# A change to a kernel

A Trainium2 kernel in raw Bass. Each change is traced through the code before it is run; then its result is given, and at the end why.

## The inputs

From the reference program:

~~~python
kernel_name = 'mk_conv_preact_d2_conv_nchw512_9ce20b'
~~~

The reference program's inputs, by name, type and shape:

~~~text
x: float32 [8, 512, 128, 128]
L0_conv_Wa: float32 [64, 64]
L0_conv_ba: float32 [64]
L0_conv_Wb: float32 [64, 64]
L0_conv_bb: float32 [64]
L0_conv_Wv: float32 [64, 64]
L0_conv_bv: float32 [64]
L1_conv_bias: float32 [512]
L1_conv_up_filter: float32 [12]
L1_conv_down_filter: float32 [12]
~~~

## The kernel

This version passes the check below. Parts that the changes do not touch are left out, as marked.

~~~python
import concourse.bass as bass
from concourse import mybir
from contextlib import ExitStack
B, C, H, W = 8, 512, 128, 128
P = 128
HEAD = 64
HPU = P // HEAD
UNITS = B * C // P
CPB = C // P
GROUP = C // 32
NG = P // GROUP
EPS = 1e-5
WB = 4
NBLK = W // WB
BS = WB * H
RING = 4
XCH = 16
IMG = 8
NBAT = P // IMG
YRING = 4
# ... lines 21 to 24 left out
UP = 2 * H + 10
# ... lines 26 to 30 left out
DR = 5
SLOPE, CLAMP = 0.2, 256.0
# ... lines 33 to 40 stand in the diff
    x_ch = x.rearrange("b (u c) h w -> (b u) c (h w)", c=P)
    x_row = x.rearrange("b (u c) h w -> (b u) h c w", c=P)
    out_row = out.rearrange("b (u c) h w -> (b u) h c w", c=P)
    ctx = ExitStack()
    with ctx:
        def sb(name, shape, dt=fp32):
            return ctx.enter_context(nc.sbuf_tensor(name, shape, dt))
        def pb(name, shape, dt=fp32):
            return ctx.enter_context(nc.psum_tensor(name, shape, dt))
        def sem(name):
            return ctx.enter_context(nc.semaphore(name))
        xc = sb("xc", [P, H * W])
        xh = sb("xh", [P, P, W])
        xc_wh = xc[:, :].rearrange("c (h w) -> c w h", w=W)
        xh_wc = xh[:, :, :].rearrange("h c w -> h w c")
# ... lines 56 to 62 stand in the diff
        ba_diag = sb("ba_diag", [P, P])
        bb_col = sb("bb_col", [P, 1])
        bv_col = sb("bv_col", [P, 1])
        bv_row = sb("bv_row", [1, P])
        bv_row4 = sb("bv_row4", [1, WB, P], bf16)
# ... lines 68 to 82 left out
        wbs = sb("wbs", [P, P])
        wvs = sb("wvs", [P, P])
        wvh = sb("wvh", [P, P], bf16)
# ... lines 86 to 94 stand in the diff
        bexp = sb("bexp", [P, RING])
        alpha = sb("alpha", [P, RING])
        sblk = sb("sblk", [P, RING])
        srun = sb("srun", [P, 1])
        rsum = sb("rsum", [P, 1])
        mrun = sb("mrun", [P, P])
# ... lines 101 to 105 left out
        xb_ = [sb(f"xb{i}", [P, WB, P], bf16) for i in range(2)]
        ev_ = pe_
        tmax = [sb(f"tmax{i}", [P, WB, HPU], bf16) for i in range(2)]
        tspr = [sb(f"tspr{i}", [P, WB, HPU, HEAD], bf16) for i in range(2)]
        rinv = [sb(f"rinv{i}", [P, WB, HPU]) for i in range(2)]
        yr_2 = [t[0:RR, :, :].rearrange("p a b -> p (a b)").bitcast(fp16).rearrange("p (t u) -> p t u", t=2) for t in xb_]
# ... lines 112 to 117 stand in the diff
        nmr1 = sb("nmr1", [P, 2])
        xn = sb("xn", [P, IMG, W])
# ... lines 120 to 122 left out
        yb = sb("yb", [P, YRING, 2, UP])
        yc = sb("yc", [P, 2, 2, REM, IMG])
        yr = sb("yr", [RR, 2, UP])
        yrb = sb("yrb", [RR, 2, REM, IMG])
# ... lines 127 to 132 stand in the diff
        xlate_wc = xlate.rearrange("p c w -> p w c")
        xhb = [xn[:, i * WB:(i + 1) * WB, :] for i in range(2)]
# ... lines 135 to 138 left out
        tiny = ps[:, 5, :]
# ... lines 140 to 146 left out
        n0_ps = ps[:, 6, 0:3]
        n1_ps = ps[:, 6, UP:UP + 2]
        o_ps = ps[:, 7, :]
        last_ps = [o_ps, dz_ps[1]]
        zr_ps = dz_ps[0]
# ... lines 152 to 157 left out
        s_xc = [sem(f"xc_pieces_loaded_{i}") for i in range(2)]
# ... lines 159 to 165 left out
        s_small = sem("vector_small_steps")
# ... lines 167 to 196 left out
        s_zz = sem("z_in_psum")
        s_zn = sem("z_sums_inverted")
# ... lines 199 to 204 stand in the diff
        s_sq1 = sem("norm1_sqrt_ready")
        s_sm1 = sem("norm1_small_steps")
# ... lines 207 to 226 left out
        s_r1 = sem("norm1_scales_ready")
# ... lines 228 to 231 left out
        ZCREDIT = 4
# ... lines 233 to 239 left out
        XCREDIT = 2
        SCREDIT = 2
        GROUPS = NG
# ... lines 243 to 246 left out
        def wait_alone(eng, semaphore, value):
            eng.wait_ge(semaphore, value)
            eng.sem_inc(s_alone, 1)
        def steps(eng, n, unroll, step, tail=1, head=0):
# ... lines 251 to 258 left out
        def _(sp):
            def load_xc(u, piece, par):
                n = H * W // XCH
                sp.dma_start(xc[:, bass.ts(piece, n)], x_ch[u, :, bass.ts(piece, n)]).then_inc(s_xc[par], 16)
            def load_xh(u, j, par):
                sp.dma_start(xh[:, bass.ts(j, IMG), :], x_row[u, :, bass.ts(j, IMG), :]).then_inc(s_xh[par], 16)
            last = (NBAT - 1) * IMG
# ... lines 266 to 283 left out
            for h in range(HPU):
# ... lines 285 to 288 left out
                sp.dma_start(bb_col[d, :], bb_.rearrange("(n a) -> n a", a=1)).then_inc(s_par, 16)
                sp.dma_start(bv_col[d, :], bv.rearrange("(n a) -> n a", a=1)).then_inc(s_par, 16)
# ... lines 291 to 293 left out
            sp.wait_ge(s_cst, 1)
            low, high = slice(0, HEAD), slice(HEAD, P)
            for k in (low, high):
                sp.dma_start(up_a[k, :, :], up_2[low, :, 0:UH]).then_inc(s_pack, 16)
                sp.dma_start(up_b[k, :, :], up_2[high, :, H:UP]).then_inc(s_pack, 16)
# ... lines 299 to 304 left out
            def unit(u, more):
                if more:
                    wait_alone(sp, s_xv, NBLK * (u + 1))
                    for i in range(2):
                        load_xc(u + 1, i, i)
                def swap_rows(n, par, half, step):
                    i = slice(half * HALF, (half + 1) * HALF)
                    hi, lo = t1[high, par, 0, i, 0:2 * P], t1[low, par, 1, i, 0:2 * P]
                    to, source = ((swap_t1[half], hi), (hi, lo), (lo, swap_t1[half]))[step]
                    if step:
                        wait_alone(sp, s_swt[half], SWAP * n + 16 * step)
                    sp.dma_start(to, source).then_inc(s_swt[half], 16)
                def batch(j, par, before, after):
                    g = NBAT * u + j
                    n = NSWT * u + j
                    if before(1):
# ... lines 321 to 328 stand in the diff
                        wait_alone(sp, s_st[par], 16 * (NBAT // 2 * u + j // 2))
                        if more:
                            load_xh(u + 1, j - 2, par)
                    if after(1):
                        wait_alone(sp, s_th, IMG * (g + 1) + HALF)
                        swap_rows(n, 1 - par, 0, 0)
                    if after(1):
                        wait_alone(sp, s_t1, IMG * (g + 1) + HALF)
                        swap_rows(n, 1 - par, 0, 1)
                        swap_rows(n, 1 - par, 0, 2)
                    if before(1):
                        wait_alone(sp, s_o, 2 * g + OCREDIT)
                        sp.dma_start(out_row[u, :, bass.ts(j - 1, IMG), :], xh[:, bass.ts(j - 1, IMG), :]).then_inc(s_st[1 - par], 16)
                    if after(1):
                        wait_alone(sp, s_th, IMG * (g + 2))
                        swap_rows(n, 1 - par, 1, 0)
                def store_last(half):
                    c, stored = last_half[half]
                    wait_alone(sp, s_o, 2 * NBAT * (u + 1) - 1 + half + OCREDIT)
                    sp.dma_start(out_row[u, :, c, :], xh[:, c, :]).then_inc(stored, 16)
                steps(sp, NBAT, 2, batch, 2)
                wait_alone(sp, s_st[0], 16 * (NBAT // 2 * (u + 1)))
# ... lines 351 to 354 left out
                wait_alone(sp, s_st[1], 16 * (NBAT // 2 * (u + 1)))
                if more:
                    load_last(u + 1, 0)
                wait_alone(sp, s_sl, 16 * (u + 1))
# ... lines 359 to 364 left out
        def _(pool):
# ... lines 366 to 410 left out
            def add_z(u, k, par):
                wait_alone(pool, s_zs, NBLK * u + k + 1 + ZCREDIT)
                xv = xh_wc[:, bass.ts(k, WB), :]
                nc.gpsimd.tensor_tensor(xv, xv, zs_[par][:].rearrange("p w h m -> p w (h m)"), ALU.add).then_inc(s_x1, 1)
            pool.sem_inc(s_x1, XCREDIT)
            pool.sem_inc(s_yq, YRING // 2)
            def clip_image(g, i, par):
# ... lines 418 to 420 left out
                if i % 2:
                    wait_alone(pool, s_yc, IMG * g + i + 1)
                    nc.gpsimd.tensor_copy(yc[:, par, :, :, i - 1:i + 1].rearrange("p c q i -> p i c q"),
                                          yb[:, (i - 1) % YRING:i % YRING + 1, :, 2 * P:UP]).then_inc(s_yq, 1)
            def remainder_high(g, par):
                v = yr[:, par, :]
                wait_alone(pool, s_yl, g + 1)
                nc.gpsimd.tensor_scalar(v, v, CLAMP, -CLAMP, ALU.min, ALU.max).then_inc(s_yrc, 1)
                wait_alone(pool, s_yrc, 4 * g + 1)
                nc.gpsimd.tensor_copy(yr_2[par][:, 0, :], v[:, 0:2 * P]).then_inc(s_yrc, 1)
            def remainder_low(g, par):
# ... lines 432 to 435 left out
                nc.gpsimd.tensor_tensor(yrb[:, par, :, :], v[:, 2 * P:UP].unsqueeze(2).to_broadcast([RR, REM, IMG]),
                                        own[:].unsqueeze(1).to_broadcast([RR, REM, IMG]), ALU.mult).then_inc(s_yrc, 1)
            def norm_low(par, q):
                c = slice(q * IMG // 4, (q + 1) * IMG // 4)
                return nc.gpsimd.tensor_tensor(xn_2[:, par, 1, c, :], xn[:, c, :], xn_2[:, par, 0, c, :], ALU.subtract)
            def norm_low_half(g, par, h):
                wait_alone(pool, s_xnh, 2 * g + h + 1)
                wait_alone(pool, s_xs, 2 * g + h + 1)
                norm_low(par, 2 * h)
                norm_low(par, 2 * h + 1).then_inc(s_xn, 1)
# ... lines 446 to 448 left out
            def first_batches(u):
                g = NBAT * u + 1
                wait_alone(pool, s_r1, GROUPS * u + 1)
                wait_alone(pool, s_xn, 2 * g)
                for h in range(2):
# ... lines 454 to 462 stand in the diff
                    if i == IMG - 1 and after(1):
                        keep_rows(g + 1, 1 - par)
                    clip_image(g, i, par)
                    if i == 1:
                        remainder_high(g, par)
# ... lines 468 to 470 left out
                    if after(2) and i >= now:
# ... lines 472 to 475 left out
                        last = norm_low(par, 2 * h + q)
                        if not before(1):
                            last = norm_low(par, 2 * h + 1)
                        if q or not before(1):
                            last.then_inc(s_xn, 1)
            with pool.Fori(0, UNITS) as u:
                for i in range(2):
                    wait_alone(pool, s_xh[i], 16 * (NBAT // 2 - 1) * (u + 1))
# ... lines 484 to 489 left out
                    spread(u, par, par)
                with pool.Fori(1, NBLK // 2) as k:
# ... lines 492 to 499 stand in the diff
        def _(act):
            act.sem_inc(s_y, YCREDIT)
            act.sem_inc(s_al, ACREDIT)
            def sqrt0(n):
                act.wait_ge(s_var0, n + 1)
                act.activation(t0, v0, ACT.Sqrt, bias=eps).then_inc(s_sq0, 1)
            def gather_c(k, r):
                act.activation(xcb[r].rearrange("p (w h) -> p w h", w=WB), xc_wh[:, bass.ts(k, WB), :],
                               ACT.Copy).then_inc(s_xcb, 1)
            def gather_first(u, k):
                for q in range(2):
                    act.wait_ge(s_xc[q], 16 * XCH // 2 * (u + 1))
                gather_c(k, k)
            def exp_block(u, k, r):
                now, last = slice(r, r + 1), slice((r - 1) % RING, (r - 1) % RING + 1)
                act.wait_ge(s_nm, NBLK * u + k + 1)
                act.activation(alpha[:, now], nrun[:, last], ACT.Exp, scale=-1.0,
                               bias=nrun[:, now]).then_inc(s_al, 1)
                act.activation(pe_[r % 2][:, :], b_ps[r], ACT.Exp, bias=bexp[:, now],
                               accum_out=sblk[:, now]).then_inc(s_p, 1)
# ... lines 520 to 522 left out
            def unit(u, more):
# ... lines 524 to 555 left out
                def norm(j, gr, h):
                    c = slice(h * HALF, (h + 1) * HALF)
                    act.wait_ge(s_xn, 2 * (NBAT * u + j - 1) + h + 1)
                    act.activation(xn[:, c, :], xh[:, bass.ds(j * IMG + h * HALF, HALF), :], ACT.Identity,
                                   scale=r1[:, gr:gr + 1], bias=nmr1[:, gr:gr + 1]).then_inc(s_xs, 1)
                def xn_high(j, par, gr, h):
                    c = slice(h * HALF, (h + 1) * HALF)
                    act.activation(xn_2[:, par, 0, c, :], xh[:, bass.ds(j * IMG + h * HALF, HALF), :], ACT.Identity,
                                   scale=r1[:, gr:gr + 1], bias=nmr1[:, gr:gr + 1]).then_inc(s_xnh, 1)
                def down_high(g, p):
                    act.wait_ge(s_dz, PAIRS * g + p + 1 + ONE)
                    act.activation(z1[:, p // 2, 0, p % 2 * 2:p % 2 * 2 + 2, :, :].rearrange("p r c h -> p (r c h)"),
                                   dz_ps[p % 2], ACT.Copy).then_inc(s_zh, 1)
                def remainder_high(g, bank):
                    act.wait_ge(s_zrp, g + 1 + ONE)
                    act.activation(zr[:, 0, :], bank[0:RR, 0:H], ACT.Copy).then_inc(s_zrh, 1)
                def batch(j, par, before, after):
                    g = NBAT * u + j
                    c0 = (u % CPB) * P + j * IMG
                    for i in range(IMG):
# ... lines 576 to 581 left out
                        act.activation(yb[:, i % YRING, :, :], y_ps[i % 2], ACT.Identity, scale=UPGAIN * GAIN,
                                       bias=bias_b[:, bass.ds(c0 + i, 1)]).then_inc(s_y, 1)
                        if after(1) and late:
                            t1_high(g + 1, i, 1 - par, 6)
                        if i == 0:
                            act.wait_ge(s_yrp, g + 1)
                            act.activation(yr[:, par, :], o_ps[0:RR, 0:UP], ACT.Identity, scale=UPGAIN * GAIN,
                                           bias=bias_r[:, bass.ds((u % CPB) * NBAT + j, 1)]).then_inc(s_yr, 1)
                        if i == 1 and before(1):
                            down_high(g - 1, 3)
                            remainder_high(g - 1, o_ps)
# ... lines 593 to 599 stand in the diff
                        now = 4 if first else LAG
                        if i == now and after(2) and par == 0:
                            act.wait_ge(s_r1, GROUPS * u + j // 2 + 2)
                        if now <= i < now + 4 and after(2):
                            if (i - now) % 2:
                                xn_high(j + 2, par, 1, (i - now) // 2)
                            else:
                                norm(j + 2, 1, (i - now) // 2)
# ... lines 608 to 615 stand in the diff
                xn_high(1, 1, 0, 0)
                for i in range(IMG):
                    t1_high(NBAT * u, i, 0, i)
# ... lines 619 to 628 stand in the diff
            for k in range(RING):
                gather_first(0, k)
            for k in range(RING):
# ... lines 632 to 636 left out
        def _(dve):
            def c_stats(k):
                return nc.vector.bn_stats(stc[:, bass.ds(k, 1), :].rearrange("p a b -> p (a b)"), xc[:, bass.ts(k, 512)])
            dve.sem_inc(s_z1, DCREDIT)
            dve.sem_inc(s_o, OCREDIT)
            dve.sem_inc(s_zs, ZCREDIT)
            dve.sem_inc(s_zr, ONE)
            dve.sem_inc(s_ma, SCREDIT)
            dve.sem_inc(s_sm1, SMALL1)
            n_par = 4 + 6 * HPU + REM
            dve.wait_ge(s_par, 16 * n_par)
# ... lines 648 to 654 stand in the diff
            nc.vector.memset(xbart[:], 0.0)
            nc.vector.tensor_scalar(bias_b[:], bias_b[:], GAIN, None, ALU.mult)
            nc.vector.tensor_scalar(bias_r[:], bias_r[:], GAIN, None, ALU.mult)
            for w in range(WB):
# ... lines 659 to 662 left out
            for k in range(TAPS):
                dve.wait_ge(s_cst_dve, k + 1)
                nc.vector.scalar_tensor_tensor(up_t[:], yflat[:, k * UP:(k + 1) * UP], f_up[:, k:k + 1], up_t[:],
                                               ALU.mult, ALU.add)
                nc.vector.scalar_tensor_tensor(dn_t[:], tflat[:, k * DB:(k + 1) * DB], f_dn[:, k:k + 1], dn_t[:],
                                               ALU.mult, ALU.add)
                o = TAPS * DB + k * IMG * DR
                nc.vector.scalar_tensor_tensor(dn_r[:].rearrange("p i q -> p (i q)"), tflat[0:RR, o:o + IMG * DR],
                                               f_dn[0:RR, k:k + 1], dn_r[:].rearrange("p i q -> p (i q)"),
                                               ALU.mult, ALU.add).then_inc(s_cst_dve, 1)
# ... lines 673 to 688 left out
            for i in range(2):
                dve.wait_ge(s_xc[i], 16 * XCH // 2)
            with dve.Fori(0, NBLK) as k:
                c_stats(k)
            def link(ins, done):
# ... lines 694 to 700 stand in the diff
            def norm0_variance(n, done):
                dve.wait_ge(s_gn0p, n + 1)
                nc.vector.tensor_scalar(sc[:, 0:2], n0_ps[:, 0:2], -1.0, None, ALU.mult).then_inc(s_nm0, 1)
# ... lines 704 to 720 stand in the diff
                dve.wait_ge(s_m, bb + 1 + MCREDIT)
                dve.wait_ge(s_al, bb + 1 + ACREDIT)
                dve.wait_ge(s_ma, bb + SCREDIT)
                nc.vector.tensor_scalar(srun[:], srun[:], alpha[:, now], sblk[:, now], ALU.mult, ALU.add)
                nc.vector.scalar_tensor_tensor(mrun[:], mrun[:], alpha[:, now], m_ps[r % 2],
                                               ALU.mult, ALU.add).then_inc(s_ma, 1)
# ... lines 727 to 729 left out
            def max_block(u, k, r, before):
                bb = NBLK * u + k
                now, last = slice(r, r + 1), slice((r - 1) % RING, (r - 1) % RING + 1)
# ... lines 733 to 737 left out
                nc.vector.tensor_scalar(nrun[:, now], nblk[:, r % 2:r % 2 + 1], bbs[:, 0:1], nrun[:, last],
                                        ALU.subtract, ALU.min).then_inc(s_nblk, 1)
                dve.wait_ge(s_nblk, 2 * bb + 2)
                nc.vector.tensor_scalar(bexp[:, now], nrun[:, now], bbs[:, 0:1], None, ALU.add).then_inc(s_nm, 1)
                if before(1):
                    copy_t(bb - 1, (r - 1) % 2)
                if before(3):
# ... lines 745 to 753 stand in the diff
                base = N_NORM0 + N_SMALL * u
                def value_max(k, par):
# ... lines 756 to 761 left out
                steps(dve, NBLK, RING, max_b, head=RING)
# ... lines 763 to 769 left out
                nc.vector.tensor_scalar(xbar[:], mrun[:], rsum[:], None, ALU.mult).then_inc(s_xbar, 1)
                dve.wait_ge(s_xbp, u + 1)
                for h in range(HPU):
                    d = slice(h * HEAD, (h + 1) * HEAD)
                    last = nc.vector.tensor_scalar(xbart[d, d], tiny[d, d], r0[d, :], nmr0[d, :], ALU.mult, ALU.add)
                last.then_inc(s_xbt, 1)
                dve.wait_ge(s_gp, u + 1)
                nc.vector.tensor_tensor(gaug[:, :, 0:HEAD], tiny[:, P:2 * P].rearrange("p (h m) -> p h m", h=HPU),
                                        ba_diag[:].rearrange("p (h m) -> p h m", h=HPU), ALU.add).then_inc(s_g, 1)
                def norm_z(k, par):
                    bb = NBLK * u + k
                    dve.wait_ge(s_x1, bb + 1)
# ... lines 782 to 786 left out
                    nc.vector.tensor_tensor(zs_[par][:], zv, rinv[par][:].unsqueeze(3).to_broadcast([P, WB, HPU, HEAD]),
                                            ALU.mult).then_inc(s_zs, 1)
                def block_stats(k):
                    for gr, st in enumerate((stc, stg)):
                        last = nc.vector.bn_stats(st[:, bass.ds(k, 1), :].rearrange("p a b -> p (a b)"),
                                                  xh[:, gr * GROUP:(gr + 1) * GROUP, bass.ts(k, WB)])
                    return last
                def max_v(k, r, before, after):
                    par = r % 2
                    if before(1):
                        value_max(k, par)
                    if before(2):
# ... lines 799 to 840 stand in the diff
                        wait_alone(dve, s_sm1, e + 2)
                        nc.vector.tensor_scalar(v1[:, 1:2], nm1[:, 1, 0:1], nm1[:, 1, 0:1], nm1[:, 1, 1:2],
                                                       ALU.mult, ALU.add).then_inc(s_sm1, 1)
                    if step == 1:
                        wait_alone(dve, s_sm1, e + 3)
                        nc.vector.tensor_scalar(v1[:, 1:2], v1[:, 1:2], 0.0, -1.0, ALU.min, ALU.mult).then_inc(s_var1, 1)
                def next_scales(q):
                    e = SMALL1 * ((GROUPS - 1) * u + q)
                    dve.wait_ge(s_sq1, GROUPS * u + q + 1)
                    nc.vector.reciprocal(r1[:, 1:2], v1[:, 1:2]).then_inc(s_sm1, 1)
                    wait_alone(dve, s_sm1, e + 4)
                    nc.vector.tensor_tensor(nmr1[:, 1:2], nm1[:, 1, 0:1], r1[:, 1:2], ALU.mult).then_inc(s_sm1, 1)
                    wait_alone(dve, s_sm1, e + 5)
                    dve.sem_inc(s_r1, 1)
                def norm(h):
                    nc.vector.tensor_scalar(xn[:, h * HALF:(h + 1) * HALF, :], xh[:, h * HALF:(h + 1) * HALF, :], nm1[:, 0, 0:1],
                                            r1[:, 0:1], ALU.add, ALU.mult).then_inc(s_xs, 1)
                def norm_low(h):
                    dve.wait_ge(s_xnh, 2 * NBAT * u + h + 1)
                    dve.wait_ge(s_xs, 2 * NBAT * u + h + 1)
                    c = slice(h * HALF, (h + 1) * HALF)
                    nc.vector.tensor_tensor(xn_2[:, 0, 1, c, :], xn[:, c, :], xn_2[:, 0, 0, c, :],
                                            ALU.subtract).then_inc(s_xn, 1)
                def t1_low(g, i, par, bank, read=None):
                    dve.wait_ge(s_th, IMG * g + i + 1)
                    if read:
                        read()
                    nc.vector.tensor_tensor(t1[:, par, 1, i, :], ps[:, bank, 0:UP], t1[:, par, 0, i, :],
                                            ALU.subtract).then_inc(s_t1, 1)
# ... lines 870 to 875 left out
                    nc.vector.tensor_tensor(zr[:, 1, :], bank[0:RR, 0:H], zr[:, 0, :], ALU.subtract).then_inc(s_zr, 1)
                def add_out(g, j, half, bank):
# ... lines 878 to 886 stand in the diff
                    dve.wait_ge(s_yr, g + 1)
                    v = yr[:, par, :]
                    nc.vector.scalar_tensor_tensor(v, v, SLOPE, v, ALU.mult, ALU.max).then_inc(s_yl, 1)
                def batch(j, par, before, after):
                    g = NBAT * u + j
                    for i in range(IMG):
# ... lines 893 to 911 stand in the diff
                            down_low(g - 1, 3)
# ... lines 913 to 924 stand in the diff
                            group_stats(j // 2 + 2, i // 2 - 1 if first else (i + 1) // 3)
                        if group and i == 0:
# ... lines 927 to 943 stand in the diff
                    max_first(u + 1, 0)
                down_low(g, 3)
                remainder_low(g, zr_ps)
                if more:
                    max_first(u + 1, 1)
                for half in range(2):
                    add_out(g, NBAT - 1, half, last_ps[half])
                if more:
                    for k in range(2, RING):
# ... lines 953 to 957 left out
        def _(pe):
            def mm(o, l, r, start, stop=True, share=False):
                return nc.tensor.matmul(o, l, r, start=start, stop=stop, skip_group_check=share)
# ... lines 961 to 969 left out
            def keep_busy(n):
                for _ in range(n):
                    mm(ps[:, 7, 0:UP], up_2[:, 0, 0:P], up_2[:, 0, :], True)
            pe.sem_inc(s_zrp, ONE)
            pe.sem_inc(s_dz, ONE)
# ... lines 975 to 978 left out
            def norm0_bias(n):
                pe.wait_ge(s_nm0, n + 1)
                mm(n0_ps[:, 2:3], wb2[:], nm0, True).then_inc(s_bvp, 1)
# ... lines 982 to 984 left out
            def sum_block(bb, par):
# ... lines 986 to 988 left out
                for w in range(WB):
                    last = mm(m_ps[par], pt_[par][:, w * H:(w + 1) * H], xhb[par][:, w, :], w == 0, w == WB - 1)
                last.then_inc(s_m, 1)
            def attend_block(u, k, r, before, after):
# ... lines 993 to 998 left out
                for w in range(WB):
                    last = nc.tensor.transpose(pt_ps[par][:, w * H:(w + 1) * H], pe_[par][:, w * H:(w + 1) * H],
# ... lines 1001 to 1004 left out
            def unit(u, more):
                def v_t(k, par):
                    pe.wait_ge(s_xb, NBLK * u + k + 1)
                    mm(vt_ps[par], ones_row[:], bv_row4[:].rearrange("a w n -> a (w n)"), True)
                    for w in range(WB):
                        last = mm(vt_ps[par][:, w * P:(w + 1) * P], xb_[par][:, w, :], wvh[:], False, True,
# ... lines 1011 to 1015 left out
                def subtract_max(k, par):
                    pe.wait_ge(s_ts, NBLK * u + k + 1)
                    for w in range(WB):
                        last = mm(v_ps[par][:, w * H:(w + 1) * H],
                                  tspr[par][:, w, :, :].rearrange("p h m -> p (h m)"), nident[:], False,
                                  True, share=True)
                    last.then_inc(s_v, 1)
# ... lines 1023 to 1029 left out
                nc.tensor.transpose(tiny[:, 0:P], xbar[:], ident[:]).then_inc(s_xbp, 1)
                pe.wait_ge(s_xbt, u + 1)
                mm(tiny[:, P:2 * P], xbart[:], wa2[:], True).then_inc(s_gp, 1)
                def z(k, par):
                    pe.wait_ge(s_e, NBLK * u + k + 1)
                    pe.wait_ge(s_zs, NBLK * u + k - 2 + 1 + ZCREDIT)
                    for w in range(WB):
                        last = mm(z_ps[par][:, w, 0:HPU * (HEAD + 1)], ev_[par][:, w * H:(w + 1) * H],
                                  gaug[:].rearrange("p h m -> p (h m)"), True)
                    last.then_inc(s_zz, 1)
                def values(k, r, before, after):
# ... lines 1041 to 1046 left out
                        subtract_max(k, par)
                    if after(2):
# ... lines 1049 to 1057 stand in the diff
                        pe.wait_ge(s_xn, 2 * g + i // HALF + 1)
                    mm3(ps[:, i, 0:UP], xn_2[:, 0, 0, i, :], xn_2[:, 0, 1, i, :], up_2[:, 0, :], up_2[:, 1, :],
                        True).then_inc(s_s1, 1)
                def up_rows(g, i, par, first=None):
                    if i % HALF == 0:
                        pe.wait_ge(s_xn, 2 * g + i // HALF + 1)
                    if i:
                        pe.wait_ge(s_t1, IMG * g + i)
                    if first:
                        first()
                    mm3(s1_ps[:, 0:UP], xn_2[:, par, 0, i, :], xn_2[:, par, 1, i, :], up_2[:, 0, :], up_2[:, 1, :],
                        True).then_inc(s_s1, 1)
                def up_columns(g, i, par, swapped=None):
# ... lines 1071 to 1073 left out
                    for c in range(2):
                        v = slice(c * P, (c + 1) * P)
                        a, b = (t1[:, par, t, i, v] for t in range(2))
                        if swapped is None:
                            last = mm3(y_ps[i % 2][:, c, :], a, b, up_2[:, 0, :], up_2[:, 1, :], True)
                        else:
                            last = mm4(y_ps[i % 2][:, c, :], a, b, True)
                    last.then_inc(s_yp, 1)
# ... lines 1082 to 1084 left out
                def down_rows(g, i, par):
# ... lines 1086 to 1094 left out
                    if r:
                        pe.wait_ge(s_yrc, 4 * (g + 1))
                        for c in range(2):
# ... lines 1098 to 1100 left out
                            last = mm3(o, yr_2[par][:, 0, v], yr_2[par][:, 1, v], dr_2[:, 0, q, :], dr_2[:, 1, q, :], False)
                        last.then_inc(s_dz, 1)
# ... lines 1103 to 1116 left out
                def remainder_columns(g, par, bank):
                    pe.wait_ge(s_yq, PAIRS * (g + 1) + YRING // 2)
                    down(bank[0:RR, 0:H], yc[:, par, 0, :, :].rearrange("p q i -> p (q i)"),
# ... lines 1120 to 1128 stand in the diff
                        first = not before(1)
                        if first and i == 0:
                            pe.wait_ge(s_t1, IMG * g + 2)
                            up_columns(g, i, par)
                        if i == 0:
# ... lines 1134 to 1141 stand in the diff
                            down_rows(g, i - LAG, par)
                        elif before(1):
# ... lines 1144 to 1147 left out
                        if before(1):
# ... lines 1149 to 1151 left out
                            if i in (2, 4):
                                half = i // 4
                                pe.wait_ge(s_z1, 4 * (g - 1) + 2 * half + 2 + DCREDIT)
                                pe.wait_ge(s_zr, g + ONE)
                                pe.wait_ge(s_o, 2 * (g - 1) + half + OCREDIT)
# ... lines 1157 to 1165 stand in the diff
                steps(pe, NBAT, 2, batch, 2)
                g = NBAT * (u + 1) - 1
                if more:
# ... lines 1169 to 1175 left out
                if more:
# ... lines 1177 to 1224 left out
~~~

## The check

Each version is built for the chip and then run in the instruction-level simulator with its race detector on. The run must end, and the outputs must be finite and agree with the reference within bounds. A version can fail by a data race, a semaphore race, a deadlock, NaN or inf, wrong values, a read of memory that it has not written, or a refusal by the build. The simulator fills memory that was never written with NaN and refuses most reads of bytes that still belong to an earlier tile. The race detector takes semaphore waits and drains, with what follows from them, as order. Queue order serves between TensorE's matmuls and transposes, except in the row-tile case below; on another engine it does not order a compute instruction's write after an earlier compute instruction's read, whatever the distance. It also counts as data races, when nothing orders them, two engines on one PSUM bank and 32-partition quadrant, reads included; two matmuls from different row tiles of one tiling mode into one bank and quadrant; and two Pool instructions in which different Q7 cores both read or both write the same 16 partitions, the cores being counted from each operand's start partition. A wait on an engine's compute instruction covers its earlier compute instructions. Most reads of SBUF or PSUM bytes last written under another tensor's name are refused, padding included.

## Change 1, to the kernel above

~~~diff
--- before.py
+++ after.py
@@ -33,8 +33,9 @@
 GAIN = 2.0 ** 0.5
 UPGAIN = 4.0
 BIG = 3.0e38
-N_NORM0 = 8
-N_SMALL = N_NORM0 + 6
+N_NORM0 = 6
+N_SMALL = N_NORM0 + 8
+EARLY = 24
 def attention_then_filters(nc, x, WaT, ba, WbT, bb_, WvT, bv, bias, fup, fdn, out):
     fp32, bf16, fp16 = mybir.dt.float32, mybir.dt.bfloat16, mybir.dt.float16
     ALU, ACT, AX = mybir.AluOpType, mybir.ActivationFunctionType, mybir.AxisListType
@@ -56,7 +57,8 @@
         ident = sb("ident", [P, P])
         nident = sb("nident", [P, P], bf16)
         avg_c = sb("avg_c", [P, P])
-        avg_p = sb("avg_p", [P, P])
+        avg_a = sb("avg_a", [P, P])
+        avg_b = sb("avg_b", [P, P])
         wa2 = sb("wa2", [P, P])
         wb2 = sb("wb2", [P, P])
         wv2 = sb("wv2", [P, P])
@@ -86,9 +88,9 @@
         bvs = sb("bvs", [P, 1])
         bbs = sb("bbs", [P, 1])
         stc = sb("stc", [P, NBLK, 6])
-        stg = sb("stg", [P, NBLK, 6])
         mvc = sb("mvc", [P, 2])
         sc = sb("sc", [P, 12])
+        exp_at = sc[:, 7:8]
         nm0, ne0, r0, nmr0, v0, t0, eps = (sc[:, i:i + 1] for i in range(7))
         nblk = sb("nblk", [P, 2])
         nrun = sb("nrun", [P, RING])
@@ -112,6 +114,7 @@
         zs_ = [t[:, :].rearrange("p (w h m) -> p w h m", w=WB, h=HPU) for t in pt_]
         sth = sb("sth", [P, 4, 6])
         mvh = sb("mvh", [P, 2, 2])
+        mva = sb("mva", [P, 2, 2])
         nm1 = sb("nm1", [P, 2, 2])
         v1 = sb("v1", [P, 2])
         r1 = sb("r1", [P, 2])
@@ -127,6 +130,7 @@
         z1 = sb("z1", [P, 2, 2, HALF, 2, H], fp16)
         zr = sb("zr", [RR, 2, H], fp16)
         swap_t1 = [pe_[h][0:HEAD, :].bitcast(fp16).rearrange("p (i u) -> p i u", i=HALF) for h in range(2)]
+        stg = yb[:, 0, :, :].rearrange("p c u -> p (c u)")[:, 0:NBLK * 6].rearrange("p (k s) -> p k s", s=6)
         xcb_all = t1[:, 0, :, :, :].rearrange("p t i u -> p (t i u)").bitcast(fp32)
         xcb = [xcb_all[:, i * BS:(i + 1) * BS] for i in range(RING)]
         xlate = xn_2[:, :, :, :, :].rearrange("p a t i w -> p (a t i w)").bitcast(fp32).rearrange("p (c w) -> p c w", w=W)
@@ -199,6 +203,7 @@
         s_zs = sem("z_normalised")
         s_x1 = sem("x1_written")
         s_st1 = sem("norm1_group_stats")
+        s_gna = sem("norm1_early_stats_ready")
         s_gn1 = sem("norm1_stats_ready")
         s_gn1p = sem("norm1_averaged")
         s_var1 = sem("norm1_variance_ready")
@@ -321,8 +326,11 @@
                         wait_alone(sp, s_t1, IMG * (g + 1))
                         swap_rows(n - 1, par, 1, 1)
                         swap_rows(n - 1, par, 1, 2)
-                    if before(1) and after(1) and more:
+                    if before(1) and after(2) and more:
                         load_xc(u + 1, j + 1, 1 - par)
+                    if not after(3) and after(2) and more:
+                        wait_alone(sp, s_xc[par], 16 * (XCH // 2 * (u + 2) - 1))
+                        load_xc(u + 1, j + 2, par)
                     if not after(1) and more:
                         load_copy(u + 1)
                     if before(2):
@@ -454,9 +462,9 @@
                     c = slice(h * HALF, (h + 1) * HALF)
                     nc.gpsimd.tensor_scalar(xn[:, c, :], xh[:, IMG + h * HALF:IMG + (h + 1) * HALF, :], nm1[:, 0, 0:1],
                                             r1[:, 0:1], ALU.add, ALU.mult).then_inc(s_xs, 1)
-                for h in range(2):
-                    norm_low_half(g, 1, h)
+                norm_low_half(g, 1, 0)
                 keep_rows(NBAT * u, 0)
+                norm_low_half(g, 1, 1)
             def clip_batch(u, j, par, before, after):
                 g = NBAT * u + j
                 for i in range(IMG):
@@ -492,8 +500,7 @@
                     for par in range(2):
                         spread(u, 2 * k + par, par)
                         add_z(u, 2 * k + par - 2, par)
-                for par in range(2):
-                    add_z(u, NBLK - 2 + par, par)
+                add_z(u, NBLK - 2, 0)
                 first_batches(u)
                 steps(pool, NBAT, 2, lambda j, par, before, after: clip_batch(u, j, par, before, after), 2)
         @block.scalar
@@ -593,7 +600,7 @@
                         if i > 1 and i % 2:
                             down_high(g, i // 2 - 1)
                         first = not before(1)
-                        if first and i == 3:
+                        if first and i == 2:
                             sqrt1(slice(1, 2), 1)
                         if i == 0 and par == 0 and before(1) and after(2):
                             sqrt1(slice(1, 2), j // 2 + 1)
@@ -608,8 +615,10 @@
                         if not after(1) and more:
                             if i % 2:
                                 gather_first(u + 1, i // 2)
-                            if i == 4:
+                            if i == 3:
                                 sqrt0(u + 1)
+                            if i == IMG - 1:
+                                act.activation(exp_at, eps, ACT.Exp)
                 act.wait_ge(s_r1, GROUPS * u + 1)
                 for h in range(2):
                     xn_high(0, 0, 0, h)
@@ -619,10 +628,14 @@
                     if i == 2:
                         xn_high(1, 1, 0, 1)
                 steps(act, NBAT, 2, batch, 2)
-                down_high(NBAT * (u + 1) - 1, 3)
-                remainder_high(NBAT * (u + 1) - 1, zr_ps)
+                g = NBAT * (u + 1) - 1
                 if more:
-                    for k in range(RING):
+                    exp_block(u + 1, 0, 0)
+                down_high(g, 3)
+                remainder_high(g, zr_ps)
+                if more:
+                    gather_c(RING, 0)
+                    for k in range(1, RING):
                         exp_first(u + 1, k)
             act.wait_ge(s_cst, 1)
             sqrt0(0)
@@ -648,7 +661,8 @@
             dve.wait_ge(s_mask, 1)
             yflat = xh[:, 0:TAPS * UP // W + 1, :].rearrange("p a b -> p (a b)")
             tflat = yb[:, :, :, :].rearrange("p a b c -> p (a b c)")
-            nc.vector.memset(avg_p[:], 1.0 / P)
+            nc.vector.memset(avg_a[:], EARLY / NBLK / P)
+            nc.vector.memset(avg_b[:], (NBLK - EARLY) / NBLK / P)
             nc.vector.memset(ones_row[:], 1.0)
             nc.vector.memset(eps, EPS)
             nc.vector.memset(gaug[:], 0.0)
@@ -694,7 +708,9 @@
                 ins.then_inc(s_small, 1)
                 wait_alone(dve, s_small, done)
             def norm0_stats(n, done):
-                link(nc.vector.memset(srun[:], 0.0), done + 1)
+                nc.vector.memset(srun[:], 0.0)
+                nc.vector.memset(nrun[:, RING - 1:RING], BIG)
+                link(nc.vector.memset(mrun[:], 0.0), done + 1)
                 link(nc.vector.bn_aggr(mvc[:], stc[:].rearrange("p a b -> p (a b)")), done + 2)
                 nc.vector.scalar_tensor_tensor(mvc[:, 1:2], mvc[:, 0:1], mvc[:, 0:1], mvc[:, 1:2], ALU.mult,
                                                ALU.add).then_inc(s_gn0, 1)
@@ -704,17 +720,16 @@
                 wait_alone(dve, s_nm0, n + 1)
                 link(nc.vector.scalar_tensor_tensor(t0, nm0, nm0, ne0, ALU.mult, ALU.add), done + 3)
                 nc.vector.tensor_scalar(v0, t0, 0.0, -1.0, ALU.min, ALU.mult).then_inc(s_var0, 1)
-            def norm0_scales(n, done):
+            def norm0_weights(n, done):
                 dve.wait_ge(s_sq0, n + 1)
                 link(nc.vector.reciprocal(r0, t0), done + 4)
-                link(nc.vector.tensor_scalar(wbs[:], wb2[:], r0, None, ALU.mult), done + 5)
-                link(nc.vector.tensor_scalar(wvs[:], wv2[:], r0, None, ALU.mult), done + 6)
+                nc.vector.tensor_scalar(wbs[:], wb2[:], r0, None, ALU.mult)
+                link(nc.vector.tensor_scalar(wvs[:], wv2[:], r0, None, ALU.mult), done + 5)
+            def norm0_bias(n, done):
                 nc.vector.tensor_copy(wvh[:], wvs[:])
                 nc.vector.tensor_tensor(nmr0, nm0, r0, ALU.mult)
                 dve.wait_ge(s_bvp, n + 1)
-                link(nc.vector.scalar_tensor_tensor(bbs[:], n0_ps[:, 2:3], r0, bb_col[:], ALU.mult, ALU.add), done + 7)
-                nc.vector.memset(nrun[:, RING - 1:RING], BIG)
-                link(nc.vector.memset(mrun[:], 0.0), done + 8)
+                link(nc.vector.scalar_tensor_tensor(bbs[:], n0_ps[:, 2:3], r0, bb_col[:], ALU.mult, ALU.add), done + 6)
                 dve.sem_inc(s_w, 1)
             def add_block(bb, r):
                 now = slice(r % RING, r % RING + 1)
@@ -745,9 +760,8 @@
                     add_block(bb - 3, r - 3)
             def max_first(u, k):
                 max_block(u, k, k, lambda b: k >= b)
-            norm0_stats(0, 0)
-            norm0_variance(0, 0)
-            norm0_scales(0, 0)
+            for step in (norm0_stats, norm0_variance, norm0_weights, norm0_bias):
+                step(0, 0)
             for k in range(RING):
                 max_first(0, k)
             def unit(u, more):
@@ -799,42 +813,54 @@
                         norm_z(k - 2, par)
                     if before(4):
                         block_stats(k - 4)
+                    if not after(RING):
+                        early_stats(k + RING - NBLK)
+                def early_stats(step):
+                    for gr, st in enumerate((stc, stg)):
+                        if step == gr:
+                            link(nc.vector.bn_aggr(mva[:, gr, :], st[:, 0:EARLY, :].rearrange("p a b -> p (a b)")), base + 2 + gr)
+                    if step == 2:
+                        for gr in range(2):
+                            last = nc.vector.scalar_tensor_tensor(mva[:, gr, 1:2], mva[:, gr, 0:1], mva[:, gr, 0:1],
+                                                                  mva[:, gr, 1:2], ALU.mult, ALU.add)
+                        last.then_inc(s_gna, 1)
                 steps(dve, NBLK, RING, max_v)
                 for k in range(2):
                     norm_z(NBLK - 2 + k, k)
+                    if k == 1:
+                        wait_alone(dve, s_zs, NBLK * (u + 1) + ZCREDIT)
+                        xv = xh_wc[:, bass.ts(NBLK - 1, WB), :]
+                        nc.vector.tensor_tensor(xv, xv, zs_[1][:].rearrange("p w h m -> p w (h m)"), ALU.add).then_inc(s_x1, 1)
                     block_stats(NBLK - 4 + k)
+                wait_alone(dve, s_x1, NBLK * (u + 1) + XCREDIT)
                 for k in range(2):
-                    wait_alone(dve, s_x1, NBLK * u + NBLK - 1 + k + XCREDIT)
                     last = block_stats(NBLK - 2 + k)
                 last.then_inc(s_st1, 1)
                 def group_stats(gr, q):
                     return nc.vector.bn_stats(sth[:, q, :], xh[:, bass.ds(gr * GROUP + q * 4, 4), :].rearrange("p c w -> p (c w)"))
                 wait_alone(dve, s_st1, (GROUPS - 1) * u + 1)
-                link(nc.vector.bn_aggr(mvh[:, 0, :], stc[:].rearrange("p a b -> p (a b)")), base + 2)
+                link(nc.vector.bn_aggr(mvh[:, 0, :], stc[:, EARLY:NBLK, :].rearrange("p a b -> p (a b)")), base + 4)
                 nc.vector.scalar_tensor_tensor(mvh[:, 0, 1:2], mvh[:, 0, 0:1], mvh[:, 0, 0:1], mvh[:, 0, 1:2],
                                                ALU.mult, ALU.add).then_inc(s_gn1, 1)
                 dve.wait_ge(s_gn1p, GROUPS * u + 1)
-                link(nc.vector.tensor_scalar(nm1[:, 0, :], tiny[:, 0:2], -1.0, None, ALU.mult), base + 3)
+                link(nc.vector.tensor_scalar(nm1[:, 0, :], tiny[:, 0:2], -1.0, None, ALU.mult), base + 5)
                 link(nc.vector.scalar_tensor_tensor(v1[:, 0:1], nm1[:, 0, 0:1], nm1[:, 0, 0:1], nm1[:, 0, 1:2],
-                                                    ALU.mult, ALU.add), base + 4)
+                                                    ALU.mult, ALU.add), base + 6)
                 nc.vector.tensor_scalar(v1[:, 0:1], v1[:, 0:1], 0.0, -1.0, ALU.min, ALU.mult).then_inc(s_var1, 1)
-                dve.wait_ge(s_sq1, GROUPS * u + 1)
-                link(nc.vector.reciprocal(r1[:, 0:1], v1[:, 0:1]), base + 5)
-                link(nc.vector.tensor_tensor(nmr1[:, 0:1], nm1[:, 0, 0:1], r1[:, 0:1], ALU.mult), base + 6)
-                dve.sem_inc(s_r1, 1)
                 def next_stats(q, step, first):
                     e = SMALL1 * ((GROUPS - 1) * u + q)
                     if step == 0:
                         wait_alone(dve, s_st1, (GROUPS - 1) * u + q)
-                        partial = stg[:] if first else sth[:]
+                        partial = stg[:, EARLY:NBLK, :] if first else sth[:]
                         nc.vector.bn_aggr(mvh[:, 1, :], partial.rearrange("p a b -> p (a b)")).then_inc(s_sm1, 1)
                     if step == 1:
                         wait_alone(dve, s_sm1, e + 1)
                         nc.vector.tensor_scalar(mvh[:, 1, 1:2], mvh[:, 1, 0:1], mvh[:, 1, 0:1], mvh[:, 1, 1:2],
                                                        ALU.mult, ALU.add).then_inc(s_gn1, 1)
-                def next_means(q):
+                def next_means(q, first):
                     dve.wait_ge(s_gn1p, GROUPS * u + q + 1)
-                    nc.vector.tensor_scalar(nm1[:, 1, :], n1_ps, -1.0, None, ALU.mult).then_inc(s_sm1, 1)
+                    nc.vector.tensor_scalar(nm1[:, 1, :], n1_ps, -1.0 if first else -NBLK / (NBLK - EARLY), None,
+                                            ALU.mult).then_inc(s_sm1, 1)
                 def next_variance(q, step):
                     e = SMALL1 * ((GROUPS - 1) * u + q)
                     if step == 0:
@@ -878,9 +904,16 @@
                     dve.wait_ge(s_op, 2 * g + half + 1)
                     v = xh[:, bass.ds(j * IMG + half * HALF, HALF), :].rearrange("p c w -> p (c w)")
                     nc.vector.tensor_tensor(v, bank, v, ALU.add).then_inc(s_o, 1)
-                for h in range(2):
-                    norm(h)
-                    norm_low(h)
+                next_stats(1, 0, True)
+                dve.wait_ge(s_sq1, GROUPS * u + 1)
+                link(nc.vector.reciprocal(r1[:, 0:1], v1[:, 0:1]), base + 7)
+                link(nc.vector.tensor_tensor(nmr1[:, 0:1], nm1[:, 0, 0:1], r1[:, 0:1], ALU.mult), base + 8)
+                dve.sem_inc(s_r1, 1)
+                norm(0)
+                next_stats(1, 1, True)
+                norm_low(0)
+                norm(1)
+                norm_low(1)
                 for i in range(IMG):
                     t1_low(NBAT * u, i, 0, i)
                 def remainder_leaky(g, par):
@@ -893,19 +926,19 @@
                         first = not before(1)
                         group = par and after(3)
                         q = 1 if first else j // 2 + 2
-                        read_means = first and i == 2 or group and i == 5
-                        if first and i == 4:
+                        read_means = group and i == 5
+                        if first and i == 3:
                             next_scales(q)
                         if i == 1 and par == 0 and before(1) and after(2):
                             next_scales(j // 2 + 1)
                         late = first and i == 0
                         if after(1) and not late:
-                            t1_low(g + 1, i, 1 - par, 6, (lambda: next_means(q)) if read_means else None)
+                            t1_low(g + 1, i, 1 - par, 6, (lambda: next_means(q, False)) if read_means else None)
                         v = yb[:, i % YRING, :, :]
                         dve.wait_ge(s_y, IMG * g + i + 1 + YCREDIT)
                         nc.vector.scalar_tensor_tensor(v, v, SLOPE, v, ALU.mult, ALU.max).then_inc(s_lr, 1)
                         if after(1) and late:
-                            t1_low(g + 1, i, 1 - par, 6)
+                            t1_low(g + 1, i, 1 - par, 6, lambda: next_means(q, True))
                         if i == 1:
                             remainder_leaky(g, par)
                         if i == 1 and before(1):
@@ -913,12 +946,10 @@
                             remainder_low(g - 1, o_ps)
                         if i > 1 and i % 2:
                             down_low(g, i // 2 - 1)
-                        if first and i in (1, 2) or group and i in (2, 3):
-                            for step in (range(2) if first else (i - 2,)):
-                                if first and i == 2:
-                                    next_variance(q, step)
-                                else:
-                                    next_stats(q, step, first)
+                        if group and i in (2, 3):
+                            next_stats(q, i - 2, False)
+                        if first and i < 2:
+                            next_variance(q, i)
                         if group and i in (6, 7):
                             next_variance(q, i - 6)
                         if par == 0 and after(4) and i in ((2, 4, 6) if first else (0, 4, 6)):
@@ -927,17 +958,22 @@
                             group_stats(q, 3).then_inc(s_st1, 1)
                         if before(1) and i in (3, 5):
                             add_out(g - 1, j - 1, i // 4, o_ps)
-                        if more and i in ((4, 7) if after(1) else (0, 1)):
+                        if more and after(2) and i in (4, 7):
                             dve.wait_ge(s_xc[par], 16 * (XCH // 2 * (u + 1) + j // 2 + 1))
-                            c_stats(2 * j + (i + 1) // 2 % 2 if not after(1) else 2 * j + i // 7)
+                            c_stats(2 * j + i // 7)
+                        if more and after(1) and not after(2) and i % 2 == 0:
+                            dve.wait_ge(s_xc[i // 4], 16 * XCH // 2 * (u + 2))
+                            c_stats(2 * j + i // 2)
                         if more and not after(1):
                             tail = base + N_SMALL - N_NORM0
+                            if i == 0:
+                                norm0_stats(u + 1, tail)
                             if i == 2:
-                                norm0_stats(u + 1, tail)
+                                norm0_variance(u + 1, tail)
                             if i == 4:
-                                norm0_variance(u + 1, tail)
-                            if i == 6:
-                                norm0_scales(u + 1, tail)
+                                norm0_weights(u + 1, tail)
+                            if i == 5:
+                                norm0_bias(u + 1, tail)
                 steps(dve, NBAT, 2, batch, 2)
                 g = NBAT * (u + 1) - 1
                 if more:
@@ -1049,9 +1085,14 @@
                         v_t(k + 2, par)
                 steps(pe, NBLK, RING, values)
                 z(NBLK - 1, 1)
-                keep_busy(42)
+                def means(o, slot, early):
+                    if early:
+                        mm(o, avg_a[:], mva[:, slot, :], True, False)
+                    mm(o, avg_b[:], mvh[:, slot, :], not early, True).then_inc(s_gn1p, 1)
+                keep_busy(24)
+                pe.wait_ge(s_gna, u + 1)
                 pe.wait_ge(s_gn1, GROUPS * u + 1)
-                mm(tiny[:, 0:2], avg_p[:], mvh[:, 0, :], True).then_inc(s_gn1p, 1)
+                means(tiny[:, 0:2], 0, True)
                 keep_busy(26)
                 def first_rows(g, i):
                     if i % HALF == 0:
@@ -1120,9 +1161,9 @@
                          yc[:, par, 1, :, :].rearrange("p q i -> p (q i)"), True)
                     mm(bank[0:RR, H - DR:H], yrb[:, par, :, :].rearrange("p q i -> p (q i)"), dn_rs[:], False, True,
                        share=True).then_inc(s_zrp, 1)
-                def group_average(q):
+                def group_average(q, first):
                     pe.wait_ge(s_gn1, GROUPS * u + q + 1)
-                    mm(n1_ps, avg_p[:], mvh[:, 1, :], True).then_inc(s_gn1p, 1)
+                    means(n1_ps, 1, first)
                 def batch(j, par, before, after):
                     g = NBAT * u + j
                     for i in range(IMG):
@@ -1134,8 +1175,8 @@
                             pe.wait_ge(s_t1, IMG * (g + 1))
                         if after(1):
                             q = 1 if first else j // 2 + 2
-                            average = first and i == 2 or par and after(3) and i == 5
-                            up_rows(g + 1, i, 1 - par, (lambda: group_average(q)) if average else None)
+                            average = first and i == 0 or par and after(3) and i == 5
+                            up_rows(g + 1, i, 1 - par, (lambda: group_average(q, first)) if average else None)
                         if not first or i:
                             up_columns(g, i, par, NSWT * u + j if before(1) else None)
                         if i >= LAG:
@@ -1157,9 +1198,9 @@
                                 down_columns(half, o_ps)
                                 down_remainder(half, o_ps)
                         if not after(1) and more:
-                            if i == 3:
+                            if i == 2:
                                 norm0_average(u + 1)
-                            if i == 5:
+                            if i == 4:
                                 norm0_bias(u + 1)
                 for i in range(IMG):
                     first_rows(NBAT * u, i)
~~~

### Trace

1. Hunks in order.
- Constants: N_NORM0 8→6, N_SMALL 14 still, EARLY=24.
- avg_p becomes avg_a and avg_b; stg loses its own tensor; exp_at is sc column 7; mva is added; stg becomes a view of yb slot 0; semaphore s_gna is new.
- SP: piece 15 of xc is loaded in batch 13 behind a wait.
- Pool: keep_rows goes between the two norm_low_half calls; add_z(31) is dropped.
- ACT: sqrt1 at i=2, sqrt0 at i=3, a dummy Exp; exp_block(u+1,0,0) goes ahead of down_high(g,3).
- DVE: norm0 is split in four, early_stats added, the last z add taken over, next_stats/next_means/next_variance moved, c_stats and norm0 re-timed.
- PE: means() with two matmuls, keep_busy 42→24, group_average at i=0, norm0 steps at i=2 and 4.

2. s_small counts. Start: norm0 links are 1,2 (stats), 3 (variance), 4,5 (weights), 6 (bias), which equals N_NORM0. Unit: base+1 lies in an omitted stretch, since the old next count was base+2. Then come base+2 and +3 (early_stats), +4 (bn_aggr), +5, +6, +7, +8. `tail = base + N_SMALL - N_NORM0` is base+8; norm0 ends at base+14, the next base. Counts agree.

3. Is early_stats run exactly for steps 0..3? `if not after(RING)` holds for k=28..31, so `k + RING - NBLK` gives 0,1,2,3, and step 3 does nothing. This needs plain integers in the peeled tail; the body of steps is left out. At k=28 blocks 0..24 are issued, and [0:24] is read. Block 23 was written at k=27. norm_z(26) lies between; its rinv handoff (s_zn, "z_sums_inverted") is in omitted lines, but a reciprocal feeding the next multiply on DVE needs a wait there, and such a wait covers block 23. For stg, the link at base+2 covers it outright. Step 2 squares in place after base+3, and s_gna rises once per unit.

4. stg in yb[:,0]: 32·6=192 floats against 2·266=532, so it fits, under yb's own name. First write is block_stats(0) at k=4, after norm_z(2) waits `s_x1 >= 32u+3`, with two credits: Pool's add_z(0) of this unit. That covers all earlier Pool reads of yb in the previous unit. DVE's own accesses precede through many waits. At the other end, next_stats(1,0,True) reads stg[24:32] before norm(0). ACT first writes yb slot 0 after PE's up_columns, which waits `s_t1 >= IMG*g+2`; those increments come from DVE after the bn_aggr. Ordered.

5. s_x1 with two incrementers. Pool gives 31 per unit, DVE one, 32 in all, plus credit 2. norm_z(31) waits 32u+32, meaning 30 Pool adds (through add_z(29)), before DVE can add its own, so the DVE increment cannot stand in. The DVE then waits `NBLK*(u+1)+XCREDIT`, which needs both engines' last adds. Next unit's k=0,1 waits are already met; k=2 needs add_z(0). No ambiguity.

6. The DVE add reads zs_[1] after `wait_alone(dve, s_zs, NBLK*(u+1)+ZCREDIT)`, its own multiply complete. It touches xh block 31, Pool block 30: disjoint. Both operands start at partition 0, in SBUF. Blocks 30 and 31 are measured after the full s_x1 wait. Block 29 needs only add_z(29), already held.

7. Averages. avg_a=24/32/128 and avg_b=8/32/128 weight the two parts properly. For q>1 only avg_b is used, a quarter of the mean, and `-NBLK / (NBLK - EARLY)` is -4: restored. Start flags: avg_a True, then avg_b False; alone, avg_b True. Nothing is issued between the two, so no start clears bank bits mid-group. The Trainium skill (PSUM page) says a start clears only bits in the bank, so the s1 matmul afterwards leaves n1_ps data standing.

8. Bank 6 at batch 0, i=0. PE has passed `s_t1 >= IMG*(g+1)`, so the first_rows bank 6 reads are over. DVE calls next_means inside t1_low after its s_th wait, so ACT's read of bank 6 has ended; PE's next write of bank 6 (i=1) waits s_t1, which follows next_means. No collision.

9. s_sm1 for q=1: step 0 gives e+1, awaited in step 1 after norm(0); next_means e+2 at i=0; next_variance(0) waits e+2, then (1) at i=1 waits e+3; ACT's sqrt1 at i=2; next_scales at DVE i=3; ACT's s_r1 wait at i=4. Each producer is earlier than its consumer, and DVE i=1 needs nothing of ACT's i=2 sqrt. The s_gn1 step precedes PE's i=0 wait.

10. xc loads. Batches 1..13 load pieces 2..14; batch 13 adds 15 with par 1. `16 * (XCH // 2 * (u + 2) - 1)` is all odd pieces through 13. Could piece 14 share a semaphore in flight with 12? SP's batch 12 ends its s_o wait after DVE batch 12's add_out at i=3 and 5. The c_stats wait for piece 12 at i=4 precedes the i=5 one, so 12 has landed. c_stats: j≤13 gives blocks 0..27; j=14 gives 28+i//2 = 28..31, with s_xc[0] for piece 14 and s_xc[1] for 15. All 32 exist before norm0_stats, whose first link covers them.

11. Last batch handshake. DVE i=0 raises s_gn0; PE averages at i=2; DVE variance at i=2; ACT sqrt0 at i=3; DVE weights at i=4; PE bias at i=4 needs s_nm0 from DVE i=2; DVE bias at i=5. PE's i=2 waits are on DVE i=1 work (s_zr) or earlier, and its i=4 wait is on add_out at DVE i=3. Bank 6 is free, since no up_rows runs with after(1) false. No cycle shows. The moved memsets of nrun and mrun follow the s_al and s_xbp waits of the unit.

12. exp_block(u+1,0) ahead of down_high(g,3). It waits s_nm from max_first(u+1,0), which DVE already issues before down_low(g,3). So PE must already deliver b(0) before any wait on that z1; ACT adds the same dependency. It writes pe_[0], the swap_t1 buffer: the last swap was awaited before PE's batch 15 columns, which ACT followed through s_yp. gather_c(RING,0) rewrites xcb[0] after b(0) consumed it. PE's printed part does not show b_ps bank numbers.

13. exp_at: column 7 of 12, outside the seven named; use of columns 7 to 11 in omitted lines is not visible. The input eps is written at setup. The result is unread. The default bias is a build matter of small risk.

14. Pool: delaying norm_low_half(g,1,1) past keep_rows(batch 0) delays only PE's i=4 row of batch 1. keep_rows' body is left out; batch 0's t1 does not depend on batch 1's second half. No loop.

15. Weighing. No printed line breaks an order or a count. The riskiest new access is stg inside yb slot 0, closed by norm_z's s_x1 wait in front and `pe.wait_ge(s_t1, IMG * g + 2)` behind. What remains is unseen: steps' integers and the scheduling of the last batch. The forecast is that it passes.

Verdict before the run: it passes the check (chance of passing: 80 in 100).

### Result

The version passed the check. It also gave the right result on a Trainium2 chip.

## Why change 1 passed

A near version failed with a data race:

~~~text
RaceCondition: Single-core race (core 0)
READ(stc) without proper synchronization with prior op WRITE(stc) which is DVE instruction #62, but this READ is only synchronized with DVE instructions through #58.
Prior Instruction I-4639 : DVE BNStats out=[dt.float32@stc_set:R[DVE_tmp_4650][[192, 128], [1, 6]]] in=[dt.float32@xc_set:R[DVE_tmp_4644][[16384, 128], [1, 512]]] 
Current Instruction I-4657 : DVE BNStatsAggregate out=[dt.float32@mvc_set:[[2, 128], [1, 2]]] in=[dt.float32@stc_set:[[192, 128], [1, 192]]]  update:S[vector_small_steps]++1
~~~

From that version to this one:

~~~diff
--- before.py
+++ after.py
@@ -711,6 +711,6 @@
                 nc.vector.memset(srun[:], 0.0)
                 nc.vector.memset(nrun[:, RING - 1:RING], BIG)
-                nc.vector.memset(mrun[:], 0.0)
-                link(nc.vector.bn_aggr(mvc[:], stc[:].rearrange("p a b -> p (a b)")), done + 1)
+                link(nc.vector.memset(mrun[:], 0.0), done + 1)
+                link(nc.vector.bn_aggr(mvc[:], stc[:].rearrange("p a b -> p (a b)")), done + 2)
                 nc.vector.scalar_tensor_tensor(mvc[:, 1:2], mvc[:, 0:1], mvc[:, 0:1], mvc[:, 1:2], ALU.mult,
                                                ALU.add).then_inc(s_gn0, 1)
@@ -719,17 +719,16 @@
                 nc.vector.tensor_scalar(sc[:, 0:2], n0_ps[:, 0:2], -1.0, None, ALU.mult).then_inc(s_nm0, 1)
                 wait_alone(dve, s_nm0, n + 1)
-                link(nc.vector.scalar_tensor_tensor(t0, nm0, nm0, ne0, ALU.mult, ALU.add), done + 2)
+                link(nc.vector.scalar_tensor_tensor(t0, nm0, nm0, ne0, ALU.mult, ALU.add), done + 3)
                 nc.vector.tensor_scalar(v0, t0, 0.0, -1.0, ALU.min, ALU.mult).then_inc(s_var0, 1)
             def norm0_weights(n, done):
                 dve.wait_ge(s_sq0, n + 1)
-                link(nc.vector.reciprocal(r0, t0), done + 3)
+                link(nc.vector.reciprocal(r0, t0), done + 4)
                 nc.vector.tensor_scalar(wbs[:], wb2[:], r0, None, ALU.mult)
-                link(nc.vector.tensor_scalar(wvs[:], wv2[:], r0, None, ALU.mult), done + 4)
+                link(nc.vector.tensor_scalar(wvs[:], wv2[:], r0, None, ALU.mult), done + 5)
             def norm0_bias(n, done):
                 nc.vector.tensor_copy(wvh[:], wvs[:])
                 nc.vector.tensor_tensor(nmr0, nm0, r0, ALU.mult)
                 dve.wait_ge(s_bvp, n + 1)
-                link(nc.vector.scalar_tensor_tensor(bbs[:], n0_ps[:, 2:3], r0, bb_col[:], ALU.mult, ALU.add), done + 5)
-                dve.sem_inc(s_small, 1)
+                link(nc.vector.scalar_tensor_tensor(bbs[:], n0_ps[:, 2:3], r0, bb_col[:], ALU.mult, ALU.add), done + 6)
                 dve.sem_inc(s_w, 1)
             def add_block(bb, r):
~~~

The easiest place to break is `norm0_stats`. In both versions its `bn_aggr` reads all 32 entries of `stc`, which `c_stats` writes on the same engine. The check takes waits and drains as order, and "a wait on an engine's compute instruction covers its earlier compute instructions". Vector queue order alone does not serve.

In the near version, `memset(mrun...)` had no `link`, so `norm0_stats` itself made no wait ahead of `bn_aggr`. The message says this: the read of `stc` is "only synchronized with DVE instructions through #58", while the BNStats write is #62. This version has `link(nc.vector.memset(mrun[:], 0.0), done + 1)`. `link` increments `s_small` and waits alone, which covers every earlier Vector write.

The pair is likely the startup call. There the loop `c_stats(k)` runs directly into the step loop's `norm0_stats`. In batch 15 the s_y wait follows PE's `pe.wait_ge(s_t1, IMG * (g + 1))`, which already covers `c_stats(31)`. The message does not name the call.

The extra link shifts the later counts to 2, 3, 4, 5 and 6. The near version's filler `dve.sem_inc(s_small, 1)` goes, so N_NORM0 = 6 still holds.

The rule comes from the check and the message. The Trainium skill's Vector page also wants a semaphore for a same-engine read after write, but says one intervening op removes the measured staleness. Three memsets intervened, so chip harm from the near version is not run and open.

The trace in hindsight. One detail was false. Step 14 says the delay touches "only PE's i=4 row of batch 1", but ACT's `norm(j + 2, 1, (i - now) // 2)` at i=6 of batch 0 also waits for that second `s_xn` increment; it comes after PE's row 4 in the pipeline, so no loop arises. No other step was found false. Step 10 decided it: "All 32 exist before norm0_stats, whose first link covers them" names the very line the near version lacked. It traced only the batch 14 to 15 call, though, and not the startup call, where that link is the only wait. Step 15 named `stg` inside `yb` as the riskiest access; that is sound, but not where the near version broke.

Steps 3, 12, 13 and 14 rested partly on left-out lines: the body of `steps`, the rinv wait, the b_ps banks, columns 7 to 11 of `sc`, and `keep_rows`. The pass settles these for the check, and the chip run gave the right result.

To carry over. When a chain of linked Vector steps is shortened, check that a wait still stands between the last statistics write and the aggregate that reads it, at every call, the startup call included. Then recount the semaphore values.
